# Transformer block with self-attention, cross-attention and top-two expert feed-forward

A Trainium2 kernel in raw Bass, and a series of changes to it. Each change is traced through the code, then its result is given.

The kernel handles four batch items. A first `run` does the attention stages of item 0, and a `Fori` loop then walks `BODY`, which pairs the feed-forward steps of item `it - 1` with the attention stages of item `it`. Each of the four compute engines has its own program over the same `BODY`, and semaphores wrapped as `Signal` (a count per iteration plus an offset) order them. The eight PSUM banks are split between `Ring` objects: `G` on banks 0 and 1, `T` on 2 and 3, `O` on 4, `FR` on 5 and 6, while bank 7 is the accumulator `Y`. The tensor engine calls `wait_free` before it refills a ring bank and increments the ring's ready semaphore after; the vector and scalar engines wait for that count and move results to SBUF. Most fp32 products are made from high and low parts, which the scalar engine and the vector or GpSimd engine split off.

## The inputs

The reference program's inputs, by name, type and shape:

~~~text
x: float32 [4, 256, 256]
ctx_2048: float32 [4, 256, 256]
L0_attn_w_attn: float32 [256, 384]
L0_attn_w_proj: float32 [256, 256]
L0_attn_norm_w: float32 [256]
L0_xattn_q_w: float32 [256, 256]
L0_xattn_q_b: float32 [256]
L0_xattn_k_w: float32 [256, 256]
L0_xattn_k_b: float32 [256]
L0_xattn_v_w: float32 [256, 256]
L0_xattn_v_b: float32 [256]
L0_xattn_k_img_w: float32 [256, 256]
L0_xattn_k_img_b: float32 [256]
L0_xattn_v_img_w: float32 [256, 256]
L0_xattn_v_img_b: float32 [256]
L0_xattn_o_w: float32 [256, 256]
L0_xattn_o_b: float32 [256]
L0_xattn_norm_q_w: float32 [256]
L0_xattn_norm_k_w: float32 [256]
L0_xattn_norm_k_img_w: float32 [256]
L0_ffn_gate_weight: float32 [8, 256]
L0_ffn_gate_up_weights: float32 [8, 352, 256]
L0_ffn_down_weights: float32 [8, 256, 176]
L0_ffn_shared_gate_up: float32 [704, 256]
L0_ffn_shared_down: float32 [256, 352]
~~~

## The kernel

This version passes the check below. Parts that the changes do not touch are left out, as marked.

~~~python
from contextlib import ExitStack
import concourse.bass as bass
from concourse import mybir
ALU = mybir.AluOpType
ACT = mybir.ActivationFunctionType
AX = mybir.AxisListType
F32 = mybir.dt.float32
F32R = mybir.dt.float32r
BF16 = mybir.dt.bfloat16
U32 = mybir.dt.uint32
P = 128
B, S, D = 4, 256, 256
TT = S // P
KC = D // P
NH, HD, NKV = 16, 16, 4
GQ = NH // NKV
QKV = D + 2 * NKV * HD
E, F, FS = 8, 176, 352
FT = E * F + FS
NCH = -(-FT // P)
FLAST = FT - (NCH - 1) * P
NEC = E * F // P
GW = FT + E
LN_EPS, RMS_EPS = 1e-5, 1e-6
MASKED = -3.0e38
NP6, SW = 6, 96
PSLOTS = 6
VW = 32
Q_BIAS, K_BIAS, V_BIAS, O_BIAS, Q_NORM, K_NORM, A_NORM = range(7)
class Signal:
    def __init__(self, sem, per):
        self.sem, self.per = sem, per
    def __call__(self, it, k):
        return self.sem, it * self.per + k
class Ring:
    def __init__(self, banks, ready, uses, wrap=True):
        self.banks, self.ready_sem, self.total = banks, ready, len(uses)
        self.place, last = {}, [None] * len(banks)
        for i, (key, reader) in enumerate(uses):
            b = i % len(banks)
            self.place[key] = [i, b, last[b]]
            last[b] = reader
        for key, reader in uses[:len(banks)]:
            if self.place[key][2] is None and wrap:
                self.place[key][2] = last[self.place[key][1]] + (-1,)
    def bank(self, key):
        return self.banks[self.place[key][1]]
    def ready(self, it, key):
        return self.ready_sem, it * self.total + self.place[key][0] + 1
    def wait_free(self, pe, it, key):
        if self.place[key][2] is None:
            return
        signal, k, *before = self.place[key][2]
        if before:
            if isinstance(it, int) and it == 0:
                return
            k -= signal.per
        pe.wait_ge(*signal(it, k))
ATTN = ["ctx", "ln0", "qkv", "self_split", "ctx_kv", "self_T", "ctx_split", "self_max", "ctx_T", "self_attn", "self_o",
        "self_proj", "ln1", "xq", "x_split", "x_T", "x_max", "x_attn", "x_o", "x_proj", "ln2"]
CHUNKS = [NCH - 1] + list(range(NEC, NCH - 1)) + list(range(NEC))
FFN = [("ffn", n) for n in range(NCH + 1)]
BODY = FFN + ATTN
def build(nc, a):
    x_v = a["x"].rearrange("b (t p) d -> b p t d", p=P)
    out_v = a["out"].rearrange("b (t p) d -> b p t d", p=P)
    def by_row_chunk(name):
        return a[name].rearrange("(c p) n -> p c n", p=P)
    with ExitStack() as ctx:
        def sb(name, shape, dt=F32):
            return ctx.enter_context(nc.sbuf_tensor(name, shape, dt))
        def sem(name):
            return ctx.enter_context(nc.semaphore(name))
        def sig(name, per):
            return Signal(sem(name), per)
        wqkv = [sb("wqkv_" + s, [P, KC, QKV], F32R) for s in "hl"]
        wp = [sb("wp_" + s, [P, KC, D], F32R) for s in "hl"]
        wq = [sb("wq_" + s, [P, KC, D], F32R) for s in "hl"]
# ... lines 79 to 83 left out
        STAGE = 896
# ... lines 85 to 112 left out
        QT = sb("QT", [SW, NH, S], BF16)
# ... lines 114 to 134 left out
        bank = [ctx.enter_context(nc.psum_tensor(f"bank{i}", [P, 512], F32)) for i in range(8)]
        Y = bank[7]
# ... lines 137 to 144 left out
        SPLITS = [("q", "k", "ck", "xq")[i] for i in range(4)]
        sp_h, sp_r, sp_m, sp_l = (sig(n, 4 * TT) for n in ("sp_h", "sp_r", "sp_m", "sp_l"))
        QT_ready, KTs_ready, KTx_ready = sig("QT_ready", 8), sig("KTs_ready", 1), sig("KTx_ready", 4)
        RMS = [st for st in ATTN if st in ("ctx_kv", "self_proj", "xq")]
# ... lines 149 to 159 left out
        g_readers = {"ln0": [(xl_ready, 1)], "ln1": [(xl_ready, 2)], "ln2": [(xl_ready, 3)],
# ... lines 161 to 164 left out
                     "self_o": [(y_ready, 1), (y_ready, 2), (yl_ready, 1)], "x_o": [(y_ready, 3), (y_ready, 4), (yl_ready, 2)],
                     "self_proj": [(res_ready, 1)], "xq": [(raw_ready, 2)], "x_proj": [(res_ready, 2)]}
        G = Ring([bank[0], bank[1]], sem("g_ready"), [((st, i), r) for st in ATTN for i, r in enumerate(g_readers.get(st, ()))])
        T = Ring([bank[2], bank[3]], sem("t_ready"),
                 [((st, h), r) for st in ATTN if st.endswith(("_max", "_attn")) for h in range(NH)
                  for r in [(head_max if st.endswith("_max") else exp_ready, (NH if st[0] == "x" else 0) + h + 1)]])
        O = Ring([bank[4]], sem("pv_ready"),
                 [((st, g), (oT_ready, 4 * (st[0] == "x") + g + 1)) for st in ATTN if st.endswith("_attn") for g in range(4)])
        f_uses = []
        for n, c in enumerate(CHUNKS):
            f_uses.append((("gu", n), (fb_ready, n + 1)))
            if n == 1:
                f_uses.append((("router", 1), (gate_step, 2)))
            if n == 2:
                f_uses.append((("router", 2), (cpT_ready, 1)))
            if c < NEC and c % 2 == 0:
                f_uses.append((("cb", c // 2), (cb_ready, c // 2 + 1)))
        FR = Ring([bank[5], bank[6]], sem("f_ready"), f_uses, wrap=False)
        pieces = [(by_row_chunk("w_attn"), wqkv[0][:], wqkv[1][:]),
                  (by_row_chunk("k_img_w"), wkv[0][:, :, 0:D], wkv[1][:, :, 0:D]),
                  (by_row_chunk("v_img_w"), wkv[0][:, :, D:], wkv[1][:, :, D:]),
                  (by_row_chunk("w_proj"), wp[0][:], wp[1][:]),
                  (by_row_chunk("q_w"), wq[0][:], wq[1][:]),
                  (by_row_chunk("o_w"), wo[0][:], wo[1][:])]
        NSMALL = len(pieces)
        for name, w, n in (("wg", wg, GW), ("wu", wu, FT)):
            for c in range(KC):
                for s0, s1 in ((0, n // 2), (n // 2, n)):
                    pieces.append((a[name][c * P:(c + 1) * P, s0:s1].unsqueeze(1), w[0][:, c:c + 1, s0:s1], w[1][:, c:c + 1, s0:s1]))
        for c0 in range(0, NCH - 1, 3):
            c1 = min(c0 + 3, NCH - 1)
            pieces.append((a["wd"][c0 * P:c1 * P, :].rearrange("(c p) n -> p c n", p=P), wd[0][:, c0:c1], wd[1][:, c0:c1]))
        pieces.append((a["wd"][(NCH - 1) * P:FT, :].unsqueeze(1), wd[0][0:FLAST, NCH - 1:NCH], wd[1][0:FLAST, NCH - 1:NCH]))
        NPIECE = len(pieces)
        W_AFTER = {"ctx": range(1, 3), "ctx_kv": range(3, NSMALL)}
# ... lines 200 to 203 left out
        def staged(n):
            rows_, c, w = pieces[n][1].shape
            assert c * w <= STAGE
            return stage[0:rows_, n % 2, 0:c * w].rearrange("p (c n) -> p c n", c=c)
        def heads(ap):
            return ap.rearrange("p (h c) -> p h c", c=HD)
        QPOS, KPOS = (slice(1, 6, 2), slice(0, 3, 2), 4), (slice(2, 5), slice(0, 2), 5)
        CUT = {"q": (lambda t: heads(rot[:, t, 0:NH * HD]), stack, NH, QPOS),
# ... lines 212 to 214 left out
        def blocks(which, t):
            return CUT[which][1][:, t].rearrange("p h (r c) -> p h r c", c=HD)
        def two(ap):
            return ap.rearrange("p (c n) -> p c n", c=2)
        def run(e, it, steps, ffn_steps, attn=True, ffn=True, after=None):
            for st in BODY:
                if isinstance(st, tuple):
                    if ffn and ffn_steps:
                        ffn_steps(it - 1, st[1])
                elif attn:
                    if st in steps:
                        steps[st](it)
                    if after:
                        after(st)
        def program(e, steps, ffn_steps, after=None):
            run(e, 0, steps, ffn_steps, ffn=False, after=after)
            with e.Fori(1, B) as it:
# ... lines 232 to 251 left out
            def store(it):
                sp.wait_ge(*x3_ready(it, 1))
                sp.dma_start(out_v[it], x2[:]).then_inc(out_done.sem, 16)
# ... lines 255 to 263 left out
        NCONST = 10
        @block.scalar
        def _(e):
            A = nc.scalar
            def weight(n):
                e.wait_ge(w_loaded[n % 2], 16 * (n // 2 + 1))
                A.copy(pieces[n][1], staged(n)).then_inc(wh_ready, 1)
            def context_high(it):
                e.wait_ge(*ctx_loaded(it, 16))
                A.copy(cT[0][:], ctxT[:]).then_inc(ch_ready.sem, 1)
            def ln(k):
                def step(it):
                    e.wait_ge(*G.ready(it, (f"ln{k}", 0)))
                    dst = fT[0] if k == 2 else xT[0]
                    A.copy(dst[:], two(G.bank((f"ln{k}", 0))[:])).then_inc(xh_ready.sem, 1)
                return step
            def cut(which, it, source_ready):
# ... lines 281 to 288 left out
            def self_split(it):
                cut("q", it, rot_ready(it, TT))
                cut("k", it, rot_ready(it, TT))
            def ctx_split(it):
                e.wait_ge(*G.ready(it, ("self_T", 3)))
                cut("ck", it, normed(it, 1))
            def x_split(it):
                cut("xq", it, normed(it, 2))
            def sumsq(st, src, ready):
                r = RMS.index(st)
                def step(it):
                    e.wait_ge(*ready(it))
                    for t in range(TT):
                        ins = A.activation(rot2[:, t, 0:D // 2].bitcast(BF16), src(t), ACT.Square, scale=D ** -0.5, accum_out=ssq[:, r, t:t + 1])
                    ins.then_inc(ssq_ready.sem, 1)
                return step
            def exps(kind, width):
                st = kind + "_attn"
                def step(it):
                    for h in range(NH):
                        n = h + (NH if kind == "x" else 0)
                        e.wait_ge(*T.ready(it, (st, h)))
                        groups = max((n - PSLOTS) // 4 + 1, 0)
                        e.wait_ge(O.ready_sem, it * O.total + groups)
                        A.activation(prob[:, n % PSLOTS, 0:width], T.bank((st, h))[:, 0:width], ACT.Exp, scale=HD ** -0.5)\
                            .then_inc(exp_ready.sem, 1)
                return step
            def y_high(kind):
                def step(it):
                    key = (kind + "_o", 2)
                    e.wait_ge(*G.ready(it, key))
                    A.copy(xT[0][:], two(G.bank(key)[:])).then_inc(yh_ready.sem, 1)
                return step
            pb = ("self_proj", 0)
            steps = {"ctx": context_high, "ln0": ln(0), "ln1": ln(1), "ln2": ln(2), "self_split": self_split,
                     "ctx_split": ctx_split, "x_split": x_split,
                     "ctx_kv": sumsq("ctx_kv", lambda t: kn[:, t], lambda it: raw_ready(it, 1)),
                     "xq": sumsq("xq", lambda t: res[:, t], lambda it: raw_ready(it, 2)),
                     "self_proj": sumsq("self_proj", lambda t: G.bank(pb)[:, t * D:(t + 1) * D], lambda it: G.ready(it, pb)),
                     "self_attn": exps("self", S + P), "x_attn": exps("x", 2 * S), "self_o": y_high("self"), "x_o": y_high("x")}
            def ffn(it, n):
                if n < NCH:
                    r = P if CHUNKS[n] < NCH - 1 else FLAST
                    e.wait_ge(*FR.ready(it, ("gu", n)))
                    if n >= 2:
                        e.wait_ge(*al_ready(it, n - 1))
                    A.activation(act[0:r, n % 2], FR.bank(("gu", n))[0:r, 0:S], ACT.Tanh, scale=0.5).then_inc(tanh_ready.sem, 1)
                if n == 1:
                    e.wait_ge(*gate_step(it, 2))
                    A.activation(gt[:, 1], gt[:, 0], ACT.Exp).then_inc(gate_exp.sem, 1)
                if n < NCH and CHUNKS[n] < NEC and CHUNKS[n] % 2 == 0:
                    j = CHUNKS[n] // 2
                    e.wait_ge(*FR.ready(it, ("cb", j)))
                    if j >= 2:
                        e.wait_ge(*fc_ready(it, 2 * (j - 1)))
                    w = 2 * S if CHUNKS[n] + 1 < NEC else S
                    A.copy(cb[:, j % 2, 0:w], FR.bank(("cb", j))[:, 0:w]).then_inc(cb_ready.sem, 1)
                if n >= 1:
                    m = n - 1
                    c = CHUNKS[m]
                    r = P if c < NCH - 1 else FLAST
                    e.wait_ge(*(fc_ready(it, c + 1) if c < NEC else fb_ready(it, m + 1)))
                    if m >= 2:
                        e.wait_ge(*down_done(it, m - 1))
                    A.copy(act_p[0][0:r, m % 2], act[0:r, m % 2]).then_inc(ah_ready.sem, 1)
# ... lines 354 to 356 left out
        def _(e):
            L = nc.gpsimd
            def weight(n):
                e.wait_ge(wh_ready, n + 1)
                L.tensor_tensor(pieces[n][2], staged(n), pieces[n][1], ALU.subtract).then_inc(wl_ready, 1)
            def context_low(it):
                e.wait_ge(*ch_ready(it, 1))
                L.tensor_tensor(cT[1][:], ctxT[:], cT[0][:], ALU.subtract).then_inc(cl_ready.sem, 1)
            def ln(k):
                def step(it):
                    e.wait_ge(*ln_mv(it, k + 1))
                    L.tensor_tensor(ve[:], mv[:, :, 1], eps[:, 0], ALU.add).then_inc(ln_ve.sem, 1)
                    e.wait_ge(*ln_ve(it, k + 1))
                    L.tensor_tensor(rstd[:], ve[:], neghalf[:], ALU.pow).then_inc(ln_rstd.sem, 1)
                return step
# ... lines 372 to 383 left out
                def step(it):
                    e.wait_ge(*ssq_ready(it, r + 1))
                    L.tensor_tensor(ms[:, r], ssq[:, r], eps[:, 1], ALU.add).then_inc(ms_ready.sem, 1)
                    e.wait_ge(*ms_ready(it, r + 1))
                    L.tensor_tensor(rrms[:, r], ms[:, r], neghalf[:], ALU.pow).then_inc(rms_ready.sem, 1)
                return step
            steps = {"ctx": context_low, "ln0": ln(0), "ln1": ln(1), "ln2": ln(2),
                     "self_split": lambda it: (cut("q", it), cut("k", it)), "ctx_split": lambda it: cut("ck", it),
                     "x_split": lambda it: cut("xq", it), "ctx_kv": rms("ctx_kv"), "self_proj": rms("self_proj"), "xq": rms("xq")}
            def ffn(it, n):
                if n >= 1:
                    m = n - 1
                    r = P if CHUNKS[m] < NCH - 1 else FLAST
                    e.wait_ge(*ah_ready(it, m + 1))
                    L.tensor_tensor(act_p[1][0:r, m % 2], act[0:r, m % 2], act_p[0][0:r, m % 2], ALU.subtract).then_inc(al_ready.sem, 1)
# ... lines 399 to 405 left out
        def _(e):
            V = nc.vector
            def carry(signal, count):
                e.wait_ge(signal, count)
                V.memset(idle[:], 0.0)
            def ln(k):
                src = (x_in, x1, x2)[k]
                def step(it):
                    if k == 0:
                        e.wait_ge(*x_loaded(it, 16))
                    else:
                        e.wait_ge(*(x1_ready, x2_ready)[k - 1](it, 1))
                    for t in range(TT):
                        ins = V.bn_stats(bn[:, t], src[:, t])
                    ins.then_inc(ln_stats.sem, 1)
                    carry(*ln_stats(it, k + 1))
                    for t in range(TT):
                        ins = V.bn_aggr(mv[:, t], bn[:, t])
                    ins.then_inc(ln_mv.sem, 1)
                    e.wait_ge(*ln_rstd(it, k + 1))
                    for t in range(TT):
                        ins = V.tensor_scalar(xn[:, t], src[:, t], mv[:, t, 0:1], rstd[:, t:t + 1], ALU.subtract, ALU.mult)
                    ins.then_inc(xn_ready.sem, 1)
                    key = (f"ln{k}", 0)
                    e.wait_ge(*xh_ready(it, k + 1))
                    hl = fT if k == 2 else xT
                    V.tensor_tensor(hl[1][:], two(G.bank(key)[:]), hl[0][:], ALU.subtract).then_inc(xl_ready.sem, 1)
                return step
            def qkv(it):
                pair = lambda ap, n: ap.rearrange("p (h c j) -> p h c j", c=HD // 2, j=2)
                n = NH + NKV
                for t in range(TT):
                    key = ("qkv", t)
                    e.wait_ge(*G.ready(it, key))
                    ps = G.bank(key)
                    qk = pair(ps[:, 0:n * HD], n)
# ... lines 442 to 450 left out
                    V.tensor_tensor(rot[:, t], rot[:, t], rot2[:, t], ALU.add).then_inc(rot_ready.sem, 1)
            def ctx_kv(it):
                for t in range(TT):
                    key = ("ctx_kv", t)
                    e.wait_ge(*G.ready(it, key))
                    ps = G.bank(key)
                    ins = V.tensor_tensor(kn[:, t], ps[:, 0:D], rows[:, K_BIAS], ALU.add)
# ... lines 458 to 460 left out
            def norm(st, buf, row):
                r = RMS.index(st)
                def step(it):
                    e.wait_ge(*rms_ready(it, r + 1))
                    for t in range(TT):
                        ins = V.scalar_tensor_tensor(buf[:, t], buf[:, t], rrms[:, r, t:t + 1], rows[:, row], ALU.mult, ALU.mult)
                    ins.then_inc(normed.sem, 1)
                return step
            def evacuate(st, count, dst, ready):
                def step(it):
                    for i in range(count):
                        e.wait_ge(*G.ready(it, (st, i)))
                        out, signal = dst(i)
                        V.tensor_copy(out, G.bank((st, i))[0:SW, :].bitcast(BF16).rearrange("p (h s) -> p h s", s=S)).then_inc(signal.sem, 1)
                return step
            def row_max(kind):
                st = kind + "_max"
                def step(it):
                    for h in range(NH):
                        e.wait_ge(*T.ready(it, (st, h)))
                        ps = T.bank((st, h))
                        if kind == "self":
                            ins = V.tensor_reduce(mx[:, h], ps[:, 0:3 * P].rearrange("p (b k) -> p b k", k=P), AX.X, ALU.max)
                        else:
                            ins = V.tensor_reduce(mx[:, h, 0:TT], two(ps[:]), AX.X, ALU.max)
                        ins.then_inc(head_max.sem, 1)
                    k = 0 if kind == "self" else 1
                    e.wait_ge(*head_max(it, (k + 1) * NH))
                    if kind == "self":
                        V.tensor_copy(nmx[:, 0], mx[:, :, 0])
                        V.tensor_tensor(nmx[:, 1], mx[:, :, 1], mx[:, :, 2], ALU.max).then_inc(nm_step.sem, 1)
                    else:
                        V.tensor_copy(nmx[:], mx[:, :, 0:TT].rearrange("p h t -> p t h")).then_inc(nm_step.sem, 1)
                    e.wait_ge(*nm_step(it, 4 * k + 1))
                    V.tensor_scalar(nmp[:, :, 0], nmx[:], -1.0, None, ALU.mult).then_inc(nm_step.sem, 1)
                    e.wait_ge(*nm_step(it, 4 * k + 2))
                    V.scalar_tensor_tensor(nmr[:], nmx[:], -1.0, nmp[:, :, 0], ALU.mult, ALU.subtract).then_inc(nm_step.sem, 1)
                    e.wait_ge(*nm_step(it, 4 * k + 3))
                    V.tensor_copy(nmp[:, :, 1], nmr[:]).then_inc(nm_step.sem, 1)
                    e.wait_ge(*nm_step(it, 4 * k + 4))
                    V.tensor_tensor(nmp[:, :, 2], nmr[:], nmp[:, :, 1], ALU.subtract).then_inc(nmp_ready.sem, 1)
                return step
            def attn(kind):
                st = kind + "_attn"
                k = 0 if kind == "self" else 1
                def step(it):
                    e.wait_ge(*G.ready(it, (st, 0)))
                    V.tensor_copy(nmT[:], G.bank((st, 0))[0:3 * NH, 0:S]).then_inc(nmT_ready.sem, 1)
                    for g in range(4):
                        e.wait_ge(*O.ready(it, (st, g)))
                        V.tensor_copy(oT[:, g], O.bank((st, g))[:, 0:S]).then_inc(oT_ready.sem, 1)
                return step
            def out_tokens(kind):
                k = 0 if kind == "self" else 1
                def step(it):
                    for t in range(TT):
                        key = (kind + "_o", t)
                        e.wait_ge(*G.ready(it, key))
                        ps = G.bank(key)[:].rearrange("p (h c) -> p h c", c=VW)
                        V.reciprocal(rden[:, t], ps[:, :, HD]).then_inc(rden_ready.sem, 1)
                        e.wait_ge(*rden_ready(it, k * TT + t + 1))
                        V.tensor_tensor(heads(xn[:, t]), ps[:, :, 0:HD], rden[:, t].unsqueeze(2).to_broadcast([P, NH, HD]), ALU.mult)\
                            .then_inc(y_ready.sem, 1)
                    key = (kind + "_o", 2)
                    e.wait_ge(*yh_ready(it, k + 1))
                    V.tensor_tensor(xT[1][:], two(G.bank(key)[:]), xT[0][:], ALU.subtract).then_inc(yl_ready.sem, 1)
                return step
            def self_proj(it):
# ... lines 529 to 536 left out
                V.tensor_tensor(x1[:], res[:], x_in[:], ALU.add).then_inc(x1_ready.sem, 1)
            def xq(it):
                key = ("xq", 0)
                e.wait_ge(*G.ready(it, key))
                V.tensor_tensor(res[:], two(G.bank(key)[:]), rows[:, Q_BIAS].unsqueeze(1).to_broadcast([P, TT, D]), ALU.add)\
                    .then_inc(raw_ready.sem, 1)
            def x_proj(it):
                key = ("x_proj", 0)
                e.wait_ge(*G.ready(it, key))
                V.tensor_tensor(res[:], two(G.bank(key)[:]), rows[:, O_BIAS].unsqueeze(1).to_broadcast([P, TT, D]), ALU.add)\
                    .then_inc(res_ready.sem, 1)
                e.wait_ge(*res_ready(it, 2))
                e.wait_ge(*out_done(it, 0)) if not isinstance(it, int) else None
                V.tensor_tensor(x2[:], res[:], x1[:], ALU.add).then_inc(x2_ready.sem, 1)
            steps = {"ln0": ln(0), "ln1": ln(1), "ln2": ln(2), "qkv": qkv, "ctx_kv": ctx_kv,
                     "ctx_split": norm("ctx_kv", kn, K_NORM), "x_split": norm("xq", res, Q_NORM),
                     "self_T": evacuate("self_T", 5, lambda i: (QT[:, 4 * i:4 * i + 4], QT_ready) if i < 4 else (KT_s[:], KTs_ready), None),
                     "ctx_T": evacuate("ctx_T", 4, lambda i: (KT_x[:, 4 * i:4 * i + 4], KTx_ready), None),
                     "x_T": evacuate("x_T", 4, lambda i: (QT[:, 4 * i:4 * i + 4], QT_ready), None),
                     "self_max": row_max("self"), "x_max": row_max("x"), "self_attn": attn("self"), "x_attn": attn("x"),
                     "self_o": out_tokens("self"), "x_o": out_tokens("x"), "self_proj": self_proj, "xq": xq, "x_proj": x_proj}
            def router(it):
                lg = FR.bank(("router", 1))[:, 0:TT * E].rearrange("p (t e) -> p t e", e=E)
                wide = lambda ap: ap.unsqueeze(2).to_broadcast([P, TT, E])
                k = [0]
                def after(ins):
                    ins.then_inc(gate_step.sem, 1)
                    k[0] += 1
                    carry(*gate_step(it, k[0]))
                e.wait_ge(*FR.ready(it, ("router", 1)))
                after(V.tensor_reduce(gm[:, 0], lg, AX.X, ALU.max))
                after(V.tensor_tensor(gt[:, 0], lg, wide(gm[:, 0]), ALU.subtract))
                e.wait_ge(*gate_exp(it, 1))
                after(V.tensor_reduce(gm[:, 1], gt[:, 1], AX.X, ALU.add))
                after(V.reciprocal(gm[:, 2], gm[:, 1]))
                after(V.tensor_tensor(gt[:, 2], gt[:, 1], wide(gm[:, 2]), ALU.mult))
                for t in range(TT):
                    ins = V.max(top[:, t], gt[:, 2, t])
                after(ins)
                for t in range(TT):
                    ins = V.max_index(topi[:, t], top[:, t], gt[:, 2, t])
                after(ins)
                after(V.tensor_copy(topf[:], topi[:]))
                for j in range(2):
                    ins = V.tensor_tensor(gt[:, 3 + j], iota_e[:].unsqueeze(1).to_broadcast([P, TT, E]),
                                          topf[:, :, j:j + 1].to_broadcast([P, TT, E]), ALU.is_equal)
                after(ins)
                after(V.tensor_tensor(gt[:, 3], gt[:, 3], gt[:, 4], ALU.add))
                after(V.tensor_tensor(gt[:, 5], gt[:, 3], gt[:, 2], ALU.mult))
                after(V.tensor_copy(cp[:, :, 0], gt[:, 5]))
                after(V.tensor_tensor(gt[:, 4], gt[:, 5], cp[:, :, 0], ALU.subtract))
                after(V.tensor_copy(cp[:, :, 1], gt[:, 4]))
                V.tensor_tensor(cp[:, :, 2], gt[:, 4], cp[:, :, 1], ALU.subtract).then_inc(cp_ready.sem, 1)
            def ffn(it, n):
                if n < NCH:
                    c = CHUNKS[n]
                    r = P if c < NCH - 1 else FLAST
                    ps = FR.bank(("gu", n))
                    slot = act[0:r, n % 2]
                    if n == 0:
                        e.wait_ge(*FR.ready(it, ("gu", 0)))
                        V.tensor_copy(lgT[FLAST:FLAST + E, :], ps[FLAST:FLAST + E, 0:S]).then_inc(lgT_ready.sem, 1)
                    e.wait_ge(*tanh_ready(it, n + 1))
                    V.scalar_tensor_tensor(slot, slot, 1.0, ps[0:r, 0:S], ALU.add, ALU.mult).then_inc(fa_ready.sem, 1)
                    e.wait_ge(*fa_ready(it, n + 1))
                    V.scalar_tensor_tensor(slot, slot, 0.5, ps[0:r, S:2 * S], ALU.mult, ALU.mult).then_inc(fb_ready.sem, 1)
                    if c < NEC:
                        e.wait_ge(*cb_ready(it, c // 2 + 1))
                        e.wait_ge(*fb_ready(it, n + 1))
                        V.tensor_tensor(slot, slot, cb[:, c // 2 % 2, c % 2 * S:(c % 2 + 1) * S], ALU.mult).then_inc(fc_ready.sem, 1)
                if n == 1:
                    router(it)
                if n == 2:
                    e.wait_ge(*FR.ready(it, ("router", 2)))
                    V.tensor_copy(cpT, FR.bank(("router", 2))[0:3 * E, 0:P].bitcast(BF16)).then_inc(cpT_ready.sem, 1)
                if n == NCH:
                    e.wait_ge(*down_done(it, NCH))
                    V.tensor_tensor(x2[:], two(Y[:]), x2[:], ALU.add).then_inc(x3_ready.sem, 1)
            V.memset(V_s[:], 0.0)
            V.memset(V_x[:], 0.0).then_inc(dve_const, 1)
            e.wait_ge(dve_const, 1)
            V.memset(V_s[:, :, :, HD:HD + 1], 1.0)
            V.memset(V_x[:, :, :, HD:HD + 1], 1.0).then_inc(dve_const, 1)
            e.wait_ge(const_loaded, 16 * NCONST)
            program(e, steps, ffn)
        @block.tensor
        def _(e):
            def product(out, lhs, lcols, rhs, rcols, chunks, first=True, rows_=P):
                todo = [(c, i, j) for c in chunks for i, j in ((0, 0), (0, 1), (1, 0))]
                for n, (c, i, j) in enumerate(todo):
                    ins = e.matmul(out, lhs[i][0:rows_, c, lcols], rhs[j][0:rows_, c, rcols], start=first and n == 0, stop=n == len(todo) - 1,
                                   skip_group_check=True)
                return ins
            def tile(t):
                return slice(t * P, (t + 1) * P)
            def weights(it, n):
                if isinstance(it, int) and it == 0:
                    e.wait_ge(wl_ready, n)
            def ln(k):
                def step(it):
                    key = (f"ln{k}", 0)
                    e.wait_ge(*xn_ready(it, k + 1))
                    if k == 0 and isinstance(it, int) and it == 0:
                        e.wait_ge(const_loaded, 16 * NCONST)
                    G.wait_free(e, it, key)
                    for c in range(KC):
                        for t in range(TT):
                            ins = e.transpose(two(G.bank(key)[:])[:, c, tile(t)], xn[:, t, c * P:(c + 1) * P], ident[:])
                    ins.then_inc(G.ready_sem, 1)
                return step
            def qkv(it):
                weights(it, 1)
                e.wait_ge(*xh_ready(it, 1))
                e.wait_ge(*xl_ready(it, 1))
                for t in range(TT):
                    key = ("qkv", t)
                    G.wait_free(e, it, key)
                    product(G.bank(key)[:, 0:QKV], xT, tile(t), wqkv, slice(0, QKV), range(KC)).then_inc(G.ready_sem, 1)
            def ctx_kv(it):
                weights(it, 3)
                e.wait_ge(*ch_ready(it, 1))
                e.wait_ge(*cl_ready(it, 1))
                for t in range(TT):
                    key = ("ctx_kv", t)
                    G.wait_free(e, it, key)
                    product(G.bank(key)[:], cT, tile(t), wkv, slice(0, 2 * D), range(KC)).then_inc(G.ready_sem, 1)
            def unstack(st, cuts):
                def step(it):
                    i = 0
                    for which in cuts:
                        _, stk, nh, _ = CUT[which]
                        e.wait_ge(*sp_l(it, (SPLITS.index(which) + 1) * TT))
                        for h0 in range(0, nh, 4):
                            key = (st, i)
                            G.wait_free(e, it, key)
                            ps = G.bank(key)[0:SW, :].bitcast(BF16).rearrange("p (h s) -> p h s", s=S)
                            for h in range(4):
                                for t in range(TT):
                                    ins = e.transpose(ps[:, h, tile(t)], stk[:, t, h0 + h, :], identb[:])
                            ins.then_inc(G.ready_sem, 1)
                            i += 1
                return step
            def self_max(it):
                e.wait_ge(*QT_ready(it, 4))
                e.wait_ge(*KTs_ready(it, 1))
                for h in range(NH):
# ... lines 683 to 688 left out
                    e.matmul(ps[:, P:3 * P], QT[:, h, P:S], KT_s[:, h // GQ, :], start=False, stop=True, skip_group_check=True)\
                        .then_inc(T.ready_sem, 1)
            def x_max(it):
                e.wait_ge(*QT_ready(it, 8))
                e.wait_ge(*KTx_ready(it, 4))
# ... lines 694 to 700 left out
            def attn(kind):
                st = kind + "_attn"
                k = 0 if kind == "self" else 1
                def values(it, g):
                    O.wait_free(e, it, (st, g))
                    out = O.bank((st, g))
                    for kt in range(TT):
                        for j in range(4):
                            h = 4 * g + j
                            if kt == 0:
                                e.wait_ge(*exp_ready(it, k * NH + h + 1))
                            v = V_s[:, kt, h // GQ, :] if kind == "self" else V_x[:, kt, h, :]
                            p = prob[:, (k * NH + h) % PSLOTS, :]
                            if kind == "self" and kt == 1:
                                o, p = out[VW * j:VW * (j + 1), P:S], p[:, S:S + P]
                            else:
                                o, p = out[VW * j:VW * (j + 1), 0:S], p[:, kt * S:(kt + 1) * S]
                            ins = e.matmul(o, v, p, start=kt == 0, stop=kt == TT - 1, skip_group_check=True, tile_position=(0, VW * j))
                    ins.then_inc(O.ready_sem, 1)
                def step(it):
                    key = (st, 0)
                    e.wait_ge(*nmp_ready(it, k + 1))
                    G.wait_free(e, it, key)
                    ps = G.bank(key)[0:3 * NH, 0:S]
                    for t in range(TT):
                        ins = e.matmul(ps[:, tile(t)], nmp[:, t].rearrange("p r h -> p (r h)"), identb[:], start=True, stop=True,
                                       skip_group_check=True)
                    ins.then_inc(G.ready_sem, 1)
                    e.wait_ge(*(v_self, v_ctx)[k](it, TT))
                    e.wait_ge(*nmT_ready(it, k + 1))
                    for h in range(NH):
                        key = (st, h)
                        ps = T.bank(key)
                        T.wait_free(e, it, key)
                        if kind == "self":
                            kT = KT_s[:, h // GQ]
                            e.matmul(ps[:, 0:3 * P].rearrange("p (b k) -> p b k", k=P)[:, 0:3:2], identb[:], mask_k[:].unsqueeze(1).to_broadcast([P, 2, P]),
                                     start=True, stop=False, skip_group_check=True)
                            e.matmul(ps[:, 0:S], sel_head[:, h:h + 1].to_broadcast([3 * NH, P]), nmT[:], start=False, stop=False, skip_group_check=True)
                            e.matmul(ps[:, S:S + P], sel_head[:, h:h + 1].to_broadcast([3 * NH, P]), nmT[:, P:S], start=False, stop=False, skip_group_check=True)
                            e.matmul(ps[:, 0:S], kT[:, 0:P], QT[:, h, :], start=False, stop=False, skip_group_check=True)
                            ins = e.matmul(ps[:, S:S + P], kT[:, P:S], QT[:, h, P:S], start=False, stop=True, skip_group_check=True)
                        else:
                            kT = KT_x[:, h]
                            e.matmul(two(ps[:]), sel_head[:, h:h + 1].to_broadcast([3 * NH, P]), nmT[:].unsqueeze(1).to_broadcast([3 * NH, 2, S]), start=True, stop=False,
                                     skip_group_check=True)
                            e.matmul(ps[:, 0:S], kT[:, 0:P], QT[:, h, :], start=False, stop=False, skip_group_check=True)
                            ins = e.matmul(ps[:, S:2 * S], kT[:, P:S], QT[:, h, :], start=False, stop=True, skip_group_check=True)
                        ins.then_inc(T.ready_sem, 1)
                        if h % 4 == 1 and h > 4:
                            values(it, h // 4 - 1)
                    values(it, 3)
                return step
            def to_tokens(kind):
                k = 0 if kind == "self" else 1
                def step(it):
                    e.wait_ge(*oT_ready(it, 4 * (k + 1)))
                    for t in range(TT):
                        key = (kind + "_o", t)
                        G.wait_free(e, it, key)
                        for g in range(4):
                            ins = e.transpose(G.bank(key)[:, g * P:(g + 1) * P], oT[:, g, tile(t)], ident[:])
                        ins.then_inc(G.ready_sem, 1)
                    key = (kind + "_o", 2)
                    G.wait_free(e, it, key)
                    e.wait_ge(*y_ready(it, (k + 1) * TT))
                    for c in range(KC):
                        for t in range(TT):
                            ins = e.transpose(two(G.bank(key)[:])[:, c, tile(t)], xn[:, t, c * P:(c + 1) * P], ident[:])
                    ins.then_inc(G.ready_sem, 1)
                return step
            def project(st, lhs, rhs, n, waits):
                def step(it):
                    weights(it, n)
                    for w, k in waits:
                        e.wait_ge(*w(it, k))
                    G.wait_free(e, it, (st, 0))
                    for t in range(TT):
                        ins = product(two(G.bank((st, 0))[:])[:, t], lhs, tile(t), rhs, slice(0, D), range(KC))
                    ins.then_inc(G.ready_sem, 1)
                return step
            steps = {"ln0": ln(0), "ln1": ln(1), "ln2": ln(2), "qkv": qkv, "ctx_kv": ctx_kv,
# ... lines 783 to 787 left out
                     "x_proj": project("x_proj", xT, wo, 6, [(yh_ready, 2), (yl_ready, 2)])}
            def ffn(it, n):
                if n == 0:
                    e.wait_ge(wl_ready, NPIECE)
                    e.wait_ge(*xh_ready(it, 3))
                    e.wait_ge(*xl_ready(it, 3))
                if n < NCH:
                    c = CHUNKS[n]
                    key = ("gu", n)
                    last = c == NCH - 1
                    FR.wait_free(e, it, key)
                    gc, uc = slice(c * P, GW if last else (c + 1) * P), slice(c * P, FT if last else (c + 1) * P)
                    ps = FR.bank(key)
                    product(ps[0:FLAST + E if last else P, 0:S], wg, gc, fT, slice(0, S), range(KC))
                    product(ps[0:FLAST if last else P, S:2 * S], wu, uc, fT, slice(0, S), range(KC)).then_inc(FR.ready_sem, 1)
                if n == 1:
                    e.wait_ge(*lgT_ready(it, 1))
                    FR.wait_free(e, it, ("router", 1))
                    for t in range(TT):
                        ins = e.matmul(FR.bank(("router", 1))[:, t * E:(t + 1) * E], lgT[FLAST:FLAST + E, tile(t)],
                                       ident[FLAST:FLAST + E, FLAST:FLAST + E], start=True, stop=True, skip_group_check=True)
                    ins.then_inc(FR.ready_sem, 1)
                if n == 2:
                    e.wait_ge(*cp_ready(it, 1))
                    FR.wait_free(e, it, ("router", 2))
                    for t in range(TT):
                        ins = e.transpose(FR.bank(("router", 2))[0:3 * E, 0:P].bitcast(BF16)[:, tile(t)], cp[:, t].rearrange("p r e -> p (r e)"), identb[:])
                    ins.then_inc(FR.ready_sem, 1)
                if n < NCH and CHUNKS[n] < NEC and CHUNKS[n] % 2 == 0:
                    j = CHUNKS[n] // 2
                    FR.wait_free(e, it, ("cb", j))
                    e.wait_ge(*cpT_ready(it, 1))
                    for i in range(2 * j, min(2 * j + 2, NEC)):
                        ins = e.matmul(FR.bank(("cb", j))[:, i % 2 * S:(i % 2 + 1) * S], sel_exp[:, i, :], cpT, start=True, stop=True,
                                       skip_group_check=True)
                    ins.then_inc(FR.ready_sem, 1)
                if n >= 1:
                    m = n - 1
                    c = CHUNKS[m]
                    r = P if c < NCH - 1 else FLAST
                    e.wait_ge(*ah_ready(it, m + 1))
                    e.wait_ge(*al_ready(it, m + 1))
                    for t in range(TT):
                        for i, (ai, wi) in enumerate(((0, 0), (0, 1), (1, 0))):
                            ins = e.matmul(two(Y[:])[:, t], act_p[ai][0:r, m % 2, tile(t)], wd[wi][0:r, c, :],
                                           start=m == 0 and t == 0 and i == 0, stop=m == NCH - 1 and i == 2, skip_group_check=True)
                    ins.then_inc(down_done.sem, 1)
            e.wait_ge(dve_const, 2)
            program(e, steps, ffn)
_OUT = ((B, S, D), "float32")
def _constants(np):
# ... lines 839 to 844 left out
    sel_head = np.tile(np.eye(NH, dtype=np.float32), (3, 1))
# ... lines 846 to 848 left out
    return {"rope_c": by_tile(np.repeat(cos, 2, axis=1)), "rope_s": by_tile(np.stack([-sin, sin], axis=-1).reshape(S, HD)),
# ... lines 850 to 853 left out
            "iota_e": np.tile(np.arange(E, dtype=np.float32), (P, 1))}
_BF16 = ("identb", "mask_q", "mask_k", "sel_head", "sel_exp")
def kernel(**inputs):
# ... lines 857 to 875 left out
    for name, v in lay.items():
        v = _np.array(v, dtype=_ml_dtypes.bfloat16) if name in _BF16 else _np.ascontiguousarray(v)
        arrays["in_" + name] = v
        aps[name] = nc.dram_tensor("in_" + name, v.shape, mybir.dt.from_np(v.dtype), kind="ExternalInput").ap()
    aps["out"] = nc.dram_tensor("out_0", _OUT[0], F32, kind="ExternalOutput").ap()
# ... lines 881 to 884 left out
~~~

## The check

Each version is built for the chip and then run in the instruction-level simulator with its race detector on. The run must end, and the outputs must be finite and agree with the reference within bounds. A version can fail by a data race (a PSUM bank conflict among them), a semaphore race, a deadlock, NaN or inf, wrong values, a read of memory that it has not written, or a refusal by the build. The simulator fills memory that was never written with NaN and refuses most reads of bytes that still belong to an earlier tile.

## Change 1, to the kernel above

~~~diff
--- before.py
+++ after.py
@@ -33,7 +33,7 @@
     def __call__(self, it, k):
         return self.sem, it * self.per + k
 class Ring:
-    def __init__(self, banks, ready, uses, wrap=True):
+    def __init__(self, banks, ready, uses):
         self.banks, self.ready_sem, self.total = banks, ready, len(uses)
         self.place, last = {}, [None] * len(banks)
         for i, (key, reader) in enumerate(uses):
@@ -41,8 +41,7 @@
             self.place[key] = [i, b, last[b]]
             last[b] = reader
         for key, reader in uses[:len(banks)]:
-            if self.place[key][2] is None and wrap:
-                self.place[key][2] = last[self.place[key][1]] + (-1,)
+            self.place[key][2] = (self.place[key][2] or last[self.place[key][1]]) + (-1,)
     def bank(self, key):
         return self.banks[self.place[key][1]]
     def ready(self, it, key):
@@ -56,11 +55,13 @@
                 return
             k -= signal.per
         pe.wait_ge(*signal(it, k))
-ATTN = ["ctx", "ln0", "qkv", "self_split", "ctx_kv", "self_T", "ctx_split", "self_max", "ctx_T", "self_attn", "self_o",
-        "self_proj", "ln1", "xq", "x_split", "x_T", "x_max", "x_attn", "x_o", "x_proj", "ln2"]
+FFN = [("ffn", n) for n in range(NCH + 1)]
+BODY = ["ctx", "ln0", FFN[0], "ln0_T", FFN[1], "qkv", "self_split", FFN[2], "ctx_kv", "self_T", FFN[3], "ctx_split", "self_max",
+        FFN[4], "self_nm", "ctx_T", "self_attn", FFN[5], "self_o", FFN[6], "self_y", FFN[7], "self_proj", "ln1", FFN[8], "ln1_T",
+        FFN[9], "xq", "x_split", FFN[10], FFN[11], "x_T", "x_max", FFN[12], "x_nm", "x_attn", FFN[13], "x_o", FFN[14], "x_y",
+        "x_proj", "ln2", "ln2_T"]
+ATTN = [st for st in BODY if isinstance(st, str)]
 CHUNKS = [NCH - 1] + list(range(NEC, NCH - 1)) + list(range(NEC))
-FFN = [("ffn", n) for n in range(NCH + 1)]
-BODY = FFN + ATTN
 def build(nc, a):
     x_v = a["x"].rearrange("b (t p) d -> b p t d", p=P)
     out_v = a["out"].rearrange("b (t p) d -> b p t d", p=P)
@@ -179,7 +180,7 @@
                 f_uses.append((("router", 2), (cpT_ready, 1)))
             if c < NEC and c % 2 == 0:
                 f_uses.append((("cb", c // 2), (cb_ready, c // 2 + 1)))
-        FR = Ring([bank[5], bank[6]], sem("f_ready"), f_uses, wrap=False)
+        FR = Ring([bank[5], bank[6]], sem("f_ready"), f_uses)
         pieces = [(by_row_chunk("w_attn"), wqkv[0][:], wqkv[1][:]),
                   (by_row_chunk("k_img_w"), wkv[0][:, :, 0:D], wkv[1][:, :, 0:D]),
                   (by_row_chunk("v_img_w"), wkv[0][:, :, D:], wkv[1][:, :, D:]),
~~~

The change drops `wrap`, so `FR` also waits across iterations, and it interleaves the `FFN` steps with attention stages in `BODY`, adding several new stage names. Two things are to be checked: whether buffers that `ffn` keeps live between steps, such as `fT`, `x2` and `cpT`, are untouched by the attention stages now between them, and whether every wait is met by work that `BODY` places no later.

`dst = fT[0] if k == 2 else xT[0]` gives `fT` to `ln2`, and `x_proj` rewrites `x2`; the new `BODY` puts `FFN[14]` before both. The `gu` matmuls also stand ahead of the `ln2` transposes on the tensor queue, where matmuls complete in program order. `cpT` is written at `n == 2` and read by the `cb` matmuls of steps 3 to 13, while the PSUM results moved out between them go to buffers of other names, among them `kn`, `QT`, `KT_s`, `KT_x`, `mx`, `nmT`, `oT`, `xn`, `xT` and `res`. In the printed lines `act`, `act_p` and `cb` are written by the `ffn` steps alone. PSUM is disjoint: `G`, `T` and `O` own banks 0 to 4, `FR` 5 and 6, `Y` 7.

The four compute engines walk one `BODY`, in which old stages and `FFN` steps each keep their relative order. Step n waits on counts of step n or earlier: `tanh_ready(it, n + 1)`, `ah_ready(it, m + 1)`, `down_done(it, m - 1)`. `x_proj` waits `out_done(it, 0)`, whose store needs the `x3_ready` that `FFN[14]` increments.

`FR`'s new waits name the previous pass's 14 `fb_ready` and 6 `cb_ready` increments, so they point backwards too.

Verdict: it passes the check.

Result: the version passed the check.

## Change 2, to the kernel above

~~~diff
--- before.py
+++ after.py
@@ -33,7 +33,7 @@
     def __call__(self, it, k):
         return self.sem, it * self.per + k
 class Ring:
-    def __init__(self, banks, ready, uses, wrap=True):
+    def __init__(self, banks, ready, uses):
         self.banks, self.ready_sem, self.total = banks, ready, len(uses)
         self.place, last = {}, [None] * len(banks)
         for i, (key, reader) in enumerate(uses):
@@ -41,15 +41,12 @@
             self.place[key] = [i, b, last[b]]
             last[b] = reader
         for key, reader in uses[:len(banks)]:
-            if self.place[key][2] is None and wrap:
-                self.place[key][2] = last[self.place[key][1]] + (-1,)
+            self.place[key][2] = (self.place[key][2] or last[self.place[key][1]]) + (-1,)
     def bank(self, key):
         return self.banks[self.place[key][1]]
     def ready(self, it, key):
         return self.ready_sem, it * self.total + self.place[key][0] + 1
     def wait_free(self, pe, it, key):
-        if self.place[key][2] is None:
-            return
         signal, k, *before = self.place[key][2]
         if before:
             if isinstance(it, int) and it == 0:
@@ -179,7 +176,7 @@
                 f_uses.append((("router", 2), (cpT_ready, 1)))
             if c < NEC and c % 2 == 0:
                 f_uses.append((("cb", c // 2), (cb_ready, c // 2 + 1)))
-        FR = Ring([bank[5], bank[6]], sem("f_ready"), f_uses, wrap=False)
+        FR = Ring([bank[5], bank[6]], sem("f_ready"), f_uses)
         pieces = [(by_row_chunk("w_attn"), wqkv[0][:], wqkv[1][:]),
                   (by_row_chunk("k_img_w"), wkv[0][:, :, 0:D], wkv[1][:, :, 0:D]),
                   (by_row_chunk("v_img_w"), wkv[0][:, :, D:], wkv[1][:, :, D:]),
@@ -505,7 +502,7 @@
                 k = 0 if kind == "self" else 1
                 def step(it):
                     e.wait_ge(*G.ready(it, (st, 0)))
-                    V.tensor_copy(nmT[:], G.bank((st, 0))[0:3 * NH, 0:S]).then_inc(nmT_ready.sem, 1)
+                    V.tensor_copy(nmT[:], G.bank((st, 0))[0:3 * NH, 0:P].bitcast(BF16)).then_inc(nmT_ready.sem, 1)
                     for g in range(4):
                         e.wait_ge(*O.ready(it, (st, g)))
                         V.tensor_copy(oT[:, g], O.bank((st, g))[:, 0:S]).then_inc(oT_ready.sem, 1)
@@ -562,7 +559,7 @@
                 def after(ins):
                     ins.then_inc(gate_step.sem, 1)
                     k[0] += 1
-                    carry(*gate_step(it, k[0]))
+                    e.wait_ge(*gate_step(it, k[0]))
                 e.wait_ge(*FR.ready(it, ("router", 1)))
                 after(V.tensor_reduce(gm[:, 0], lg, AX.X, ALU.max))
                 after(V.tensor_tensor(gt[:, 0], lg, wide(gm[:, 0]), ALU.subtract))
@@ -608,7 +605,7 @@
                     router(it)
                 if n == 2:
                     e.wait_ge(*FR.ready(it, ("router", 2)))
-                    V.tensor_copy(cpT, FR.bank(("router", 2))[0:3 * E, 0:P].bitcast(BF16)).then_inc(cpT_ready.sem, 1)
+                    V.tensor_copy(cpT[:], FR.bank(("router", 2))[0:3 * E, 0:P].bitcast(BF16)).then_inc(cpT_ready.sem, 1)
                 if n == NCH:
                     e.wait_ge(*down_done(it, NCH))
                     V.tensor_tensor(x2[:], two(Y[:]), x2[:], ALU.add).then_inc(x3_ready.sem, 1)
@@ -721,10 +718,9 @@
                     key = (st, 0)
                     e.wait_ge(*nmp_ready(it, k + 1))
                     G.wait_free(e, it, key)
-                    ps = G.bank(key)[0:3 * NH, 0:S]
-                    for t in range(TT):
-                        ins = e.matmul(ps[:, tile(t)], nmp[:, t].rearrange("p r h -> p (r h)"), identb[:], start=True, stop=True,
-                                       skip_group_check=True)
+                    ps = G.bank(key)[0:3 * NH, 0:P].bitcast(BF16)
+                    for t in range(TT):
+                        ins = e.transpose(ps[:, tile(t)], nmp[:, t].rearrange("p r h -> p (r h)"), identb[:])
                     ins.then_inc(G.ready_sem, 1)
                     e.wait_ge(*(v_self, v_ctx)[k](it, TT))
                     e.wait_ge(*nmT_ready(it, k + 1))
~~~

The change makes `FR` wait across iterations, produces `nmT` from a BF16 transpose instead of a matmul, replaces `carry` in the router by a plain wait, and slices `cpT`. Two things are to be checked: whether the transpose's writer and the `nmT` copy address the same PSUM bytes in the same order, and whether each router instruction still follows its `gate_step` count without the `idle` memset.

`G.bank(key)[0:3 * NH, 0:P].bitcast(BF16)` turns 128 fp32 columns into 256 bf16 columns on 48 partitions. `tile(0)` fills bytes 0 to 255 and `tile(1)` bytes 256 to 511. The Trainium skill, "PSUM — Partial Sum Buffer", says a 2-byte transpose writes two elements at a time as one 4-byte word, each element at its own address when runs are unit-step, even and 4-byte aligned; these are. The copy into `nmT` reads the same expression after `G.ready(it, (st, 0))`, which the second transpose raises. The old identity matmul gave the same bf16 values in fp32.

`after` puts a `gate_step` increment on each of 14 router steps and then waits for that count. The Trainium skill, "VectorE: DVE Perf Modes", names the semaphore among the things that each remove a stale same-engine read-after-write; the `idle` memset carried no router data. `gate_step(it, 2)` still starts the scalar exponential.

`("gu", 0)` and `("gu", 1)` now ask for the previous pass's 14 and 6 reader increments, zero in the first pass, and `cpT[:]` covers all of `cpT`.

Verdict: it passes the check.

Result: the version passed the check.

## Change 3, on top of change 1

~~~diff
--- before.py
+++ after.py
@@ -33,7 +33,7 @@
     def __call__(self, it, k):
         return self.sem, it * self.per + k
 class Ring:
-    def __init__(self, banks, ready, uses):
+    def __init__(self, banks, ready, uses, wrap=True):
         self.banks, self.ready_sem, self.total = banks, ready, len(uses)
         self.place, last = {}, [None] * len(banks)
         for i, (key, reader) in enumerate(uses):
@@ -41,7 +41,8 @@
             self.place[key] = [i, b, last[b]]
             last[b] = reader
         for key, reader in uses[:len(banks)]:
-            self.place[key][2] = (self.place[key][2] or last[self.place[key][1]]) + (-1,)
+            if self.place[key][2] is None and wrap:
+                self.place[key][2] = last[self.place[key][1]] + (-1,)
     def bank(self, key):
         return self.banks[self.place[key][1]]
     def ready(self, it, key):
@@ -180,7 +181,7 @@
                 f_uses.append((("router", 2), (cpT_ready, 1)))
             if c < NEC and c % 2 == 0:
                 f_uses.append((("cb", c // 2), (cb_ready, c // 2 + 1)))
-        FR = Ring([bank[5], bank[6]], sem("f_ready"), f_uses)
+        FR = Ring([bank[5], bank[6]], sem("f_ready"), f_uses, wrap=False)
         pieces = [(by_row_chunk("w_attn"), wqkv[0][:], wqkv[1][:]),
                   (by_row_chunk("k_img_w"), wkv[0][:, :, 0:D], wkv[1][:, :, 0:D]),
                   (by_row_chunk("v_img_w"), wkv[0][:, :, D:], wkv[1][:, :, D:]),
~~~

The change restores the `wrap` argument of `Ring` and passes `wrap=False` for `FR`, so the first use of each of its banks waits on no reader. Two things are to be checked: whether other waits order the last `fb_ready` and `cb_ready` readers of `bank[5]` and `bank[6]` before the next iteration's first writes, and whether `G`, `T` and `O` keep their waits across iterations.

`FR` makes 22 uses of two banks per pass. The last on `bank[5]` is `("gu", 13)`, read until `fb_ready` 14; the last on `bank[6]` is `("cb", 5)`, read until `cb_ready` 6. In `FFN[14]` the tensor engine waits `ah_ready(it, 14)`. The scalar engine increments it after `fc_ready(it, 11)`, because `CHUNKS[13]` is 10. The vector instruction behind that eleventh `fc_ready` itself waits `cb_ready(it, 6)` and `fb_ready(it, 14)`. Both readers are therefore finished before the tensor queue passes that wait. The next pass's `("gu", 0)` and `("gu", 1)` sit later on the same queue, whose matmuls start in program order, whatever attention stages lie between.

`G`, `T` and `O` are built without the argument, so `wrap=True` holds. Their first uses, two, two and one, fall on unused banks, have `None` in `place[key][2]`, and receive `last[...] + (-1,)`, the tuple of the version it starts from. Only `FR` keeps `None`, and `wait_free` still opens with `if self.place[key][2] is None:` and returns.

Verdict: it passes the check.

Result: the version passed the check.

## Change 4, to the kernel above

~~~diff
--- before.py
+++ after.py
@@ -33,7 +33,7 @@
     def __call__(self, it, k):
         return self.sem, it * self.per + k
 class Ring:
-    def __init__(self, banks, ready, uses, wrap=True):
+    def __init__(self, banks, ready, uses):
         self.banks, self.ready_sem, self.total = banks, ready, len(uses)
         self.place, last = {}, [None] * len(banks)
         for i, (key, reader) in enumerate(uses):
@@ -41,15 +41,12 @@
             self.place[key] = [i, b, last[b]]
             last[b] = reader
         for key, reader in uses[:len(banks)]:
-            if self.place[key][2] is None and wrap:
-                self.place[key][2] = last[self.place[key][1]] + (-1,)
+            self.place[key][2] = (self.place[key][2] or last[self.place[key][1]]) + (-1,)
     def bank(self, key):
         return self.banks[self.place[key][1]]
     def ready(self, it, key):
         return self.ready_sem, it * self.total + self.place[key][0] + 1
     def wait_free(self, pe, it, key):
-        if self.place[key][2] is None:
-            return
         signal, k, *before = self.place[key][2]
         if before:
             if isinstance(it, int) and it == 0:
@@ -179,7 +176,7 @@
                 f_uses.append((("router", 2), (cpT_ready, 1)))
             if c < NEC and c % 2 == 0:
                 f_uses.append((("cb", c // 2), (cb_ready, c // 2 + 1)))
-        FR = Ring([bank[5], bank[6]], sem("f_ready"), f_uses, wrap=False)
+        FR = Ring([bank[5], bank[6]], sem("f_ready"), f_uses)
         pieces = [(by_row_chunk("w_attn"), wqkv[0][:], wqkv[1][:]),
                   (by_row_chunk("k_img_w"), wkv[0][:, :, 0:D], wkv[1][:, :, 0:D]),
                   (by_row_chunk("v_img_w"), wkv[0][:, :, D:], wkv[1][:, :, D:]),
~~~

The change removes the `wrap` option and the early return in `wait_free`, so the first use of each `FR` bank waits on that bank's last reader in the previous iteration. Two things are to be checked: whether the counts that `("gu", 0)` and `("gu", 1)` wait for are reachable in every iteration, the first included, and whether `place[key][2]` is set for every key given to `wait_free`.

`f_uses` has 22 entries. `bank[5]` ends with `("gu", 13)`, reader `(fb_ready, 14)`, and `bank[6]` with `("cb", 5)`, reader `(cb_ready, 6)`. One pass increments `fb_ready` 14 times and `cb_ready` 6 times, once per even chunk from 0 to 10; `fb_ready(it, n + 1)` and `cb_ready(it, c // 2 + 1)` mean the right increment in later passes only if `per` is 14 and 6. After `k -= signal.per`, pass j asks for 14j and 6j. The loop hands `ffn` the non-integer `it - 1`, so its first pass waits for 0 and proceeds. Later passes ask for what earlier ones gave: `FFN[14]` has waited `ah_ready(it, 14)`, which stands behind `fc_ready(it, 11)` and so behind both readers.

`Ring` stores `last[b]` with each use. From index `len(banks)` on, that bank has had a reader. The first `len(banks)` uses fall on distinct empty banks, hold `None`, and `or` replaces it by the bank's final reader plus `(-1,)`. Each key thus has a tuple to unpack, and the removed early return had nothing left to catch.

Verdict: it passes the check.

Result: the version passed the check.
